# A change to a kernel

A Trainium2 kernel in raw Bass. Each change is traced through the code before it is run; then its result is given, and at the end why.

## The inputs

From the reference program:

~~~python
kernel_name = 'mk_vit_tower_d4_tok_img512_r4_fbfe20'
~~~

The reference program's inputs, by name, type and shape:

~~~text
x: float32 [64, 3, 96, 96]
L0_tok_w: float32 [128, 768]
L0_tok_b: float32 [128]
L0_attn_w_qkv: float32 [384, 128]
L0_attn_w_proj: float32 [128, 128]
L0_attn_b_proj: float32 [128]
L0_attn_ln_gamma: float32 [128]
L0_attn_ln_beta: float32 [128]
L0_ffn_rw: float32 [7, 128]
L0_ffn_rb: float32 [7]
L0_ffn_w1: float32 [8, 128, 512]
L0_ffn_b1: float32 [8, 512]
L0_ffn_w2: float32 [8, 512, 128]
L0_ffn_b2: float32 [8, 128]
L1_attn_W_in: float32 [128, 772]
L1_attn_conv_w: float32 [512, 4]
L1_attn_conv_b: float32 [512]
L1_attn_dt_bias: float32 [4]
L1_attn_A_log: float32 [4]
L1_attn_D_skip: float32 [4]
L1_attn_gnorm_w: float32 [256]
L1_attn_W_out: float32 [256, 128]
L1_attn_n1_g: float32 [128]
L1_attn_n1_b: float32 [128]
L1_attn_ffn_w1: float32 [128, 512]
L1_attn_ffn_b1: float32 [512]
L1_attn_ffn_w2: float32 [512, 128]
L1_attn_ffn_b2: float32 [128]
L1_attn_n3_g: float32 [128]
L1_attn_n3_b: float32 [128]
L1_ffn_Wr: float32 [128, 8]
L1_ffn_br: float32 [8]
L1_ffn_W1: float32 [8, 128, 512]
L1_ffn_b1: float32 [8, 512]
L1_ffn_W2: float32 [8, 512, 128]
L1_ffn_b2: float32 [8, 128]
L2_attn_WQ: float32 [8, 128, 64]
L2_attn_WV: float32 [8, 128, 64]
L2_attn_WU: float32 [512, 128]
L2_ffn_Wg: float32 [128, 8]
L2_ffn_W1: float32 [8, 128, 256]
L2_ffn_b1: float32 [8, 256]
L2_ffn_W2: float32 [8, 256, 128]
L2_ffn_b2: float32 [8, 128]
L3_attn_wq: float32 [8, 64, 16]
L3_attn_wk: float32 [8, 64, 16]
L3_attn_wv: float32 [8, 64, 16]
L3_attn_wo: float32 [128, 512]
L3_attn_gamma: float32 [128]
L3_attn_beta: float32 [128]
L3_ffn_r_w1: float32 [128, 32]
L3_ffn_r_b1: float32 [32]
L3_ffn_r_w2: float32 [32, 3]
L3_ffn_r_b2: float32 [3]
L3_ffn_wq0: float32 [128, 128]
L3_ffn_wk0: float32 [128, 128]
L3_ffn_wv0: float32 [128, 128]
L3_ffn_wo0: float32 [128, 128]
L3_ffn_wq1: float32 [128, 128]
L3_ffn_wk1: float32 [128, 64]
L3_ffn_wv1: float32 [128, 64]
L3_ffn_wo1: float32 [128, 128]
L3_ffn_wq2: float32 [128, 128]
L3_ffn_wk2: float32 [128, 16]
L3_ffn_wv2: float32 [128, 16]
L3_ffn_wo2: float32 [128, 128]
~~~

## The kernel

This version passes the check below. Parts that the changes do not touch are left out, as marked.

~~~python
from contextlib import ExitStack, contextmanager
import numpy as np
import concourse.bass as bass
from concourse import mybir
F32 = mybir.dt.float32
BF16 = mybir.dt.bfloat16
F32R = mybir.dt.float32r
ALU = mybir.AluOpType
ACT = mybir.ActivationFunctionType
AX = mybir.AxisListType.X
BATCH = 64
S = 36
# ... lines 13 to 16 left out
P = TB * S
G = -(-BATCH // TB)
# ... lines 19 to 27 left out
def steps(eng, step, depth, count=G):
# ... lines 29 to 31 left out
    with eng.Fori(0, (count - first) // 2) as j:
# ... lines 33 to 38 left out
def at_least(eng, sem, value):
    if not isinstance(value, int) or value > 0:
        eng.wait_ge(sem, value)
# ... lines 42 to 52 left out
    def sem(name):
        made.append((again or stack).enter_context(nc.semaphore(f"{prefix}_{name}")))
        return made[-1]
# ... lines 56 to 73 left out
def patch_phase(nc, m, io):
    with ExitStack() as ctx:
        sem = ctx.enter_context(semaphores(nc, m, "tok"))
# ... lines 77 to 91 left out
        def _(sp):
            sp.dma_start(tokw[:, :], io["tokw"]).then_inc(w_loaded, 16)
            for n, (c, k) in enumerate(CHUNKS):
# ... lines 95 to 124 left out
        def _(act):
            act.dma_start(m.const[:, :], io["const"]).then_inc(c_loaded, 16)
            act.dma_start(m.cols[:, :], io["cols"]).then_inc(b_loaded, 16)
            for n, (c, k) in enumerate(CHUNKS):
# ... lines 129 to 132 left out
            for n, (c, k) in enumerate(CHUNKS):
# ... lines 134 to 140 left out
        def _(dve):
            for n, (c, k) in enumerate(CHUNKS):
# ... lines 143 to 157 left out
    def tensor(self, pe):
        pass
    def scalar(self, act):
        pass
# ... lines 162 to 181 left out
    def tensor(self, pe):
        pe.wait_ge(self.loaded, 32)
        pe.matmul(self.m.bank[0][:, 0:256], self.f_in[:, 0:128], self.f_in[:, 128:384], start=True, stop=True).then_inc(self.psum, 1)
        for tile in range(2):
            for c in range(4):
                mm = pe.matmul(self.m.bank[1][:, tile * 128:(tile + 1) * 128],
                               self.f_in[:, 640 + c * 256 + tile * 128:640 + c * 256 + (tile + 1) * 128],
                               self.f_in[:, 1664 + c * 128:1664 + (c + 1) * 128], start=(c == 0), stop=(c == 3))
        mm.then_inc(self.psum, 1)
    def scalar(self, act):
        act.wait_ge(self.psum, 1)
        act.activation(self.wqk[:, 0, 256:512], self.m.bank[0][:, 0:256], ACT.Copy).then_inc(self.copied, 1)
        act.wait_ge(self.psum, 2)
        act.activation(self.wo[:, :, :].rearrange("p t d -> p (t d)"), self.m.bank[1][:, 0:2 * D], ACT.Copy).then_inc(self.copied, 1)
# ... lines 196 to 199 left out
class Mixture:
    def __init__(self, nc, m, ctx, sem, name, io, bias, func, experts, chunks, gates, room, lead, aside=None):
# ... lines 202 to 205 left out
        self.m, self.bias, self.func, self.experts, self.chunks, self.lead = m, bias, func, experts, chunks, lead
        self.w, self.b1, self.b2, self.router = (io[f"{name}_w1"], io[f"{name}_w2"]), io[f"{name}_b1a"], io[f"{name}_b2t"], io[f"{name}_router"]
        self.nb = len(BLOCKS)
        self.last = experts * self.nb
        self.ring = (lead + 1) * chunks
        self.w_loaded, self.w_high, self.w_split = ([sem(f"{s}{k}") for k in range(2)] for s in ("w_loaded", "w_high", "w_split"))
        self.r_loaded, self.b_loaded = sem("r_loaded"), sem("b_loaded")
        self.r_high, self.r_split = sem("r_high"), sem("r_split")
        self.x_stats, self.x_steps, self.xn_ready = sem("x_stats"), sem("x_steps"), sem("xn_ready")
        self.xt_psum, self.x_high, self.x_split = sem("xt_psum"), sem("x_high"), sem("x_split")
        self.lg_psum, self.lg_part, self.lg_ready = sem("lg_psum"), sem("lg_part"), sem("lg_ready")
        self.hid_psum, self.hid_full, self.hid_high, self.hid_low = sem("hid_psum"), sem("hid_full"), sem("hid_high"), sem("hid_low")
        self.y_psum, self.y_used, self.summed = sem("y_psum"), sem("y_used"), sem("summed")
        self.gs_ready, self.gt_psum, self.gt_ready, self.g_stored = sem("gs_ready"), sem("gt_psum"), sem("gt_ready"), sem("g_stored")
        self.g_loaded, self.lazied = [sem(f"g_loaded{k}") for k in range(4)], sem("lazied")
        self.back_psum, self.h_done = sem("back_psum"), sem("h_done")
        n = chunks * 128
        self.ws = [sb(f"ws{k}", [128, n]) for k in range(2)]
        self.wp = [sb(f"wp{k}", [128, 2, 2, n], F32R) for k in range(2)]
        self.b1s, self.b2s = sb("b1s", [128, experts * chunks]), sb("b2s", [128, experts])
# ... lines 226 to 232 left out
        self.gated_y = room[:, 4 * 512:6 * 512].rearrange("p (c k) -> p c k", c=2)
# ... lines 234 to 244 left out
    def gate_used(self, k):
        if k >= 2 * self.nb:
            return self.y_used, k + 1
        return (self.y_used, self.nb + k // 2 + 1) if k % 2 else (self.lazied, k // 2 + 1)
    def sync(self, sp):
# ... lines 250 to 274 left out
        for e in range(2, self.experts):
            if e + 1 < self.experts:
# ... lines 277 to 289 left out
    def split_down(self, pool, e):
        pool.wait_ge(self.w_loaded[1], (e + 1) * 16)
        if e > 1:
            pool.wait_ge(self.y_psum, (e - 1) * self.nb)
        self.split(pool, e, 1)
    def split(self, pool, e, k):
        high, low = self.wp[k][:, e % 2, 0, :], self.wp[k][:, e % 2, 1, :]
        pool.tensor_tensor(high, self.ws[k][:, :], self.m.one.broadcast_to([128, self.chunks * 128]), ALU.mult).then_inc(self.w_high[k], 1)
        pool.wait_ge(self.w_high[k], e + 1)
        pool.tensor_tensor(low, self.ws[k][:, :], high, ALU.subtract).then_inc(self.w_split[k], 1)
# ... lines 300 to 315 left out
    def high(self, act, g, psum, turned):
        act.wait_ge(self.xt_psum, turned)
        act.activation(self.xp[:, 0, g * P:(g + 1) * P], psum, ACT.Copy).then_inc(self.x_high, 1)
    def low(self, dve, g, psum, copied):
# ... lines 320 to 335 left out
    def up(self, pe, i):
        e, n, t0, w = self.block(i)
        if n == 0:
            pe.wait_ge(self.w_split[0], e + 1)
        if e == 0:
            pe.wait_ge(self.x_split, self.groups_in((t0 + w) // 128))
        for c in range(self.chunks):
            q = i * self.chunks + c
            at_least(pe, self.hid_full, q - 3)
            for a, b in PARTS:
                mm = pe.matmul(self.m.quad_bank[:, q % 4, 0:w], self.wp[0][:, e % 2, a, c * 128:(c + 1) * 128],
                               self.xp[:, b, t0:t0 + w], start=((a, b) == PARTS[0]), stop=((a, b) == PARTS[-1]))
            mm.then_inc(self.hid_psum, 1)
    def down(self, pe, i):
        e, n, t0, w = self.block(i)
        if n == 0:
            pe.wait_ge(self.w_split[1], e + 1)
        at_least(pe, self.y_used, i - 1)
        for c in range(self.chunks):
            q = i * self.chunks + c
            pe.wait_ge(self.hid_high, q + 1)
            for a in range(2):
                pe.matmul(self.y_bank(i)[:, 0:w], self.wp[1][:, e % 2, a, c * 128:(c + 1) * 128], self.hi[:, q % self.ring, 0:w],
                          start=(c == 0 and a == 0), stop=False)
        for c in range(self.chunks):
            q = i * self.chunks + c
            pe.wait_ge(self.hid_low, q + 1)
            mm = pe.matmul(self.y_bank(i)[:, 0:w], self.wp[1][:, e % 2, 0, c * 128:(c + 1) * 128], self.lo[:, q % self.ring, 0:w],
                           start=False, stop=(c == self.chunks - 1))
        mm.then_inc(self.y_psum, 1)
# ... lines 366 to 374 left out
    def gelu_high(self, act, i, c):
# ... lines 376 to 378 left out
        at_least(act, self.y_psum, i - self.lead)
        act.activation(self.hi[:, q % self.ring, 0:w], self.full[:, q % 4, 0:w], ACT.Copy).then_inc(self.hid_high, 1)
    def hidden(self, act, i):
        for c in range(self.chunks):
            self.gelu(act, i, c)
            if c:
                self.gelu_high(act, i, c - 1)
        self.gelu_high(act, i, self.chunks - 1)
    def lows(self, dve, i):
        e, n, t0, w = self.block(i)
        for c in range(self.chunks):
            q = i * self.chunks + c
            dve.wait_ge(self.hid_high, q + 1)
            at_least(dve, self.y_psum, i - self.lead)
            dve.tensor_tensor(self.lo[:, q % self.ring, 0:w], self.full[:, q % 4, 0:w], self.hi[:, q % self.ring, 0:w],
                              ALU.subtract).then_inc(self.hid_low, 1)
    def raw(self, dve, n):
# ... lines 396 to 398 left out
        dve.wait_ge(self.y_psum, n + 1)
        dve.tensor_scalar(self.sums[:, t0:t0 + w], self.y_bank(n)[:, 0:w], self.b2s[:, 0:1], None, ALU.add).then_inc(self.y_used, 1)
    def take_gates(self, eng, e, n):
        k = self.gate_at(e, n)
        eng.wait_ge(self.g_loaded[k % 4], 16 * (k // 4 + 1))
        return k
    def lazy(self, pool, n):
        _, _, t0, w = self.block(n)
        k = self.take_gates(pool, 0, n)
        pool.wait_ge(self.y_used, n + 1)
        x = self.sums[:, t0:t0 + w]
        pool.tensor_tensor(x, x, self.gb[:, k % 4, 0:w], ALU.mult).then_inc(self.lazied, 1)
    def gated(self, dve, i):
        e, n, t0, w = self.block(i)
        k = self.take_gates(dve, e, n)
        dve.wait_ge(self.y_psum, i + 1)
        if i - 2 >= self.nb:
# ... lines 416 to 430 stand in the diff
        both = psum[:, 0:(end - first) * 16].rearrange("p (g a e) -> p g a e", a=2, e=8)
        dve.tensor_tensor(lg, both[:, :, 0, :], self.bias.unsqueeze(1).broadcast_to([128, end - first, 8]), ALU.add).then_inc(self.lg_part, 1)
        dve.wait_ge(self.lg_part, part)
        dve.tensor_tensor(lg, lg, both[:, :, 1, :], ALU.add).then_inc(self.lg_ready, 1)
    def gpsimd(self, pool):
        for e in range(1, self.experts):
            self.split_up(pool, e)
            self.split_down(pool, e)
            for n in range(self.nb if e == 2 else 0):
# ... lines 440 to 445 stand in the diff
            pe.wait_ge(self.gs_ready, 1)
            for k in range(2):
                mm = pe.transpose(m.bank[1][0:4 * NT, k * 128:(k + 1) * 128], self.gs[:, 4 * k:4 * k + 4, :].rearrange("p e t -> p (e t)"), m.ident[:, :])
            mm.then_inc(self.gt_psum, 1)
        def back(j):
            c, k = CHUNKS[j]
            pe.wait_ge(self.summed, self.last - 2 * nb + min(nb, -(-(c + k) * P // 512)))
            at_least(pe, self.h_done, j - 1)
            for g in range(k):
                tokens = min(P, NT * 128 - (c + g) * P)
                mm = pe.transpose(m.bank[j % 2][0:tokens, g * D:(g + 1) * D], self.sums[:, (c + g) * P:(c + g) * P + tokens], m.ident[:, :])
            mm.then_inc(self.back_psum, 1)
        for i in range(downs, self.last):
            if ups <= i + self.lead < self.last:
                self.up(pe, i + self.lead)
            self.down(pe, i)
            if i == 1 + self.lead:
                turn_gates()
            if i == nb and self.aside is not None:
                pe.wait_ge(self.gt_ready, 1)
                self.aside.tensor(pe)
            if i > self.last - nb:
                back(i - (self.last - nb) - 1)
        for j in range(nb - 1, len(CHUNKS)):
            keep_busy(pe, m, m.quad_bank[:, 0, :], 1)
            back(j)
    def scalar(self, act, done):
        for i in range(done, self.last):
            self.hidden(act, i)
            if i == 1 + 2 * self.lead:
                act.wait_ge(self.gt_psum, 1)
                act.activation(self.gT[:, :, :].rearrange("p a k -> p (a k)"), self.m.bank[1][0:4 * NT, 0:256], ACT.Copy).then_inc(self.gt_ready, 1)
            if i == self.nb + self.lead and self.aside is not None:
                self.aside.scalar(act)
    def vector(self, dve, done):
        m, nb = self.m, self.nb
        def finish(j):
            c, k = CHUNKS[j]
            dve.wait_ge(self.back_psum, j + 1)
            full = k if (c + k) * P <= NT * 128 else k - 1
            h = m.H[:, c * D:(c + full) * D]
            ins = dve.tensor_tensor(h, h, m.bank[j % 2][0:P, 0:full * D], ALU.add)
            if full < k:
                rows = NT * 128 - (c + full) * P
                h = m.H[0:rows, (c + full) * D:(c + k) * D]
                ins = dve.tensor_tensor(h, h, m.bank[j % 2][0:rows, full * D:k * D], ALU.add)
            ins.then_inc(self.h_done, 1)
        dve.wait_ge(self.lg_ready, 2)
        self.gates_first(dve)
        for i in range(self.last):
            e, n = divmod(i, nb)
            if done <= i + self.lead < self.last:
                self.lows(dve, i + self.lead)
            if e == 0:
                self.raw(dve, n)
                if n < len(self.gates_last):
                    self.gates_last[n](dve)
                if n == len(self.gates_last) - 1:
                    dve.drain()
# ... lines 505 to 518 stand in the diff
def attention_phase(nc, m, name, w, hd=HD, ending="add", early=None, follow=None, channel_stats=None):
    row = SLOT if hd == HD else hd
    heads_tile = 128 // row
    spare = row >= hd + TB
    used = hd + TB if spare else hd
    tiles = NH // heads_tile
# ... lines 525 to 529 left out
    joined = lambda eng, step, depth: [step(t, t % 2) for t in range(G + 8)]
# ... lines 531 to 533 left out
    with ExitStack() as ctx:
        sem = ctx.enter_context(semaphores(nc, m, name))
# ... lines 536 to 557 left out
        y_psum = sem("y_psum")
# ... lines 559 to 603 left out
        mix = follow(nc, m, ctx, lambda n: sem("f_" + n), late) if follow is not None else None
# ... lines 605 to 665 left out
        def _(pe):
# ... lines 667 to 705 left out
            def step(t, par):
# ... lines 707 to 709 left out
                for i, g in enumerate(turned_in(t)):
# ... lines 711 to 727 left out
                if live(t, 5):
# ... lines 729 to 732 left out
                    elif live(t, 4):
# ... lines 734 to 742 left out
                    mm.then_inc(y_psum, 1)
# ... lines 744 to 748 left out
                if live(t, 3):
# ... lines 750 to 752 left out
                    elif live(t, 2):
# ... lines 754 to 781 left out
                if mix is not None:
                    after_step(t)
            def after_step(t):
                if t == G + 3:
# ... lines 786 to 802 stand in the diff
            def turned(g, par, half):
                act.wait_ge(pt_psum, g * 2 + half + 1)
                at_least(act, o_psum, g - 1)
                act.activation(pT[:, par, 4 * half:4 * half + 4, :].rearrange("p n j -> p (n j)"),
# ... lines 807 to 822 left out
            def step(t, par):
# ... lines 824 to 829 left out
                for i, g in enumerate(turned_in(t)):
                    mix.high(act, g, turn_at(i), turned_by(t))
# ... lines 832 to 849 left out
                for c in range(mix.chunks if mix is not None else 0):
                    if t in (G + 3, G + 5):
                        mix.gelu(act, (t - G - 3) // 2, c)
                    if t in (G + 4, G + 6):
# ... lines 854 to 861 stand in the diff
                dve.memset(v[:, :, :, hd:row].rearrange("p a n c -> p (a n) c"), 0.0)
            dve.drain().then_inc(pads_set, 1)
            if marked:
                dve.wait_ge(marks_psum, 1)
# ... lines 866 to 877 left out
            def step(t, par):
# ... lines 879 to 881 left out
                for i, g in enumerate(turned_in(t)):
                    mix.low(dve, g, turn_at(i), turned_by(t))
# ... lines 884 to 893 left out
                if live(t, 5):
                    g = t - 5
                    dve.wait_ge(y_psum, g + 1)
# ... lines 897 to 899 left out
                    elif ending == "channels":
# ... lines 901 to 905 left out
                if live(t, 4):
# ... lines 907 to 912 left out
                    dve.tensor_copy(recs[:, par, :, :].rearrange("p (t r) c -> p t r c", t=tiles),
                                    rec[:, :].rearrange("p (r t) -> p t r", t=tiles).unsqueeze(3)
# ... lines 915 to 947 left out
                if live(t, 4):
                    g = t - 4
                    dve.wait_ge(o_psum, g + 1)
                    at_least(dve, o_done, g)
                    dve.tensor_copy(recT[:, :], z_at).then_inc(o_read, 1)
# ... lines 953 to 960 stand in the diff
                mix.logits(dve, qkbank[0], early_tiles, NT, 2)
                mix.vector(dve, 2)
def wide_attention_phase(nc, m, name, io, weights, arriving, follow):
    hd, tiles, nb = 64, 4, len(CHUNKS)
    scale = hd ** -0.5
    last = G + 3
# ... lines 967 to 969 left out
    with ExitStack() as ctx:
        sem = ctx.enter_context(semaphores(nc, m, name))
# ... lines 972 to 981 left out
        o_psum, o_done, y_psum, y_done = sem("o_psum"), sem("o_done"), sem("y_psum"), sem("y_done")
# ... lines 983 to 1002 left out
        mix = follow(nc, m, ctx, lambda n: sem("f_" + n), late)
# ... lines 1004 to 1014 left out
        def _(pool):
# ... lines 1016 to 1040 left out
            for t in range(last):
# ... lines 1042 to 1057 left out
        def _(pe):
# ... lines 1059 to 1064 left out
            def project(s, n):
# ... lines 1066 to 1072 left out
                elif i > 8:
# ... lines 1074 to 1107 left out
            for t in range(last):
                if (g := group(t, 0)) is not None:
                    scores(g, 0)
                for i, g in enumerate(turned_in(t)):
# ... lines 1112 to 1124 left out
                if (g := group(t, 2)) is not None:
# ... lines 1126 to 1134 left out
                    mm.then_inc(y_psum, 1)
                if t == G:
                    pe.wait_ge(shift_ready, 2 * G)
                    pe.wait_ge(mix.lg_ready, 1)
                    mix.up(pe, 0)
# ... lines 1140 to 1159 left out
                            n = 4 * (tile // 2) + 2 * b + tile % 2
                            mm = pe.matmul(obank[hd * b:hd * (b + 1), tile * P:(tile + 1) * P], v[:, g % 2, 2 * tile + b, :], pT[:, g % 2, n, :],
                                           start=True, stop=True)
                    mm.then_inc(o_psum, 1)
# ... lines 1164 to 1171 stand in the diff
                c, k = CHUNKS[s]
                act.wait_ge(x_rstd, s + 1)
                for g in range(c, c + k):
# ... lines 1175 to 1207 left out
            for t in range(last):
# ... lines 1209 to 1213 left out
                for i, g in enumerate(turned_in(t)):
                    mix.high(act, g, turn_at(i), turned_by(t))
# ... lines 1216 to 1227 left out
                    exponentials(g, 1)
                for c in range(mix.chunks):
                    if t > G:
# ... lines 1231 to 1238 stand in the diff
                c, k = CHUNKS[s]
                arriving.add(dve, s)
                for g in range(c, c + k):
# ... lines 1242 to 1263 left out
            def divide(g, half):
# ... lines 1265 to 1268 left out
                dve.tensor_tensor(E[:, g % 2, here, :], E[:, g % 2, here, :], rec[:, g % 2, here].unsqueeze(2).broadcast_to([P, 4, P]),
# ... lines 1270 to 1282 left out
            for t in range(last):
# ... lines 1284 to 1290 left out
                for i, g in enumerate(turned_in(t)):
                    mix.low(dve, g, turn_at(i), turned_by(t))
# ... lines 1293 to 1300 left out
                if (g := group(t, 2)) is not None:
                    dve.wait_ge(y_psum, g + 1)
# ... lines 1303 to 1308 left out
                    mix.stats(dve, g)
                if t // 4 + 1 < nb:
                    odd(t // 4 + 1, 2 * (t % 4) + 1)
                if (g := group(t, 1)) is not None:
# ... lines 1313 to 1321 stand in the diff
    def then(instruction):
        count[0] += 1
        instruction.then_inc(sem, 1)
        eng.wait_ge(sem, count[0])
    return then
def first_best(dve, m, then, dst, src, tmp, top, shape):
    w = shape[-1]
    then(dve.tensor_reduce(top, src, AX, ALU.max))
    then(dve.tensor_tensor(tmp, src, top.unsqueeze(2).broadcast_to(shape), ALU.is_ge))
    then(dve.tensor_tensor(tmp, tmp, m.rank[0:shape[0], 0:w].unsqueeze(1).broadcast_to(shape), ALU.mult))
    then(dve.tensor_reduce(top, tmp, AX, ALU.max))
    then(dve.tensor_tensor(dst, tmp, top.unsqueeze(2).broadcast_to(shape), ALU.is_equal))
def tree_gates(m, sem, sb):
# ... lines 1335 to 1342 left out
    def last(dve):
# ... lines 1344 to 1347 left out
        for i in range(2):
            up = (left, right)[i][:, :, 0:1]
            for side in range(2):
                then(dve.tensor_tensor(lv1[:, :, 2 * i + side:2 * i + side + 1], up, (left, right)[side][:, :, 1 + i:2 + i], ALU.mult))
        for side in range(2):
            then(dve.tensor_tensor(gate[:, :, side:8:2], lv1[:, :, :], (left, right)[side][:, :, 3:7], ALU.mult))
    return first, middle, (last,)
def best_gates(m, sem, sb):
# ... lines 1356 to 1360 left out
    wide = lambda x: x[:, :].unsqueeze(2).broadcast_to(shape)
# ... lines 1362 to 1375 left out
    def last(dve):
# ... lines 1377 to 1381 left out
    return first, middle, (probabilities, last)
ES = 8
ROUTE = {}
for _name, _width in (("ones", 8 * G), ("full", NT), ("tile", 43), ("slot", 128), ("high", G), ("low", G)):
# ... lines 1386 to 1390 left out
        self.m, self.tiles, self.ring = m, tiles, 6
# ... lines 1392 to 1404 left out
    def add(self, dve, n):
        c, k = CHUNKS[n]
        for g in range(c, c + k):
            dve.wait_ge(self.fetched[g], 16)
            rows = BATCH * S - (G - 1) * P if g == G - 1 else P
            h = self.m.H[0:rows, g * D:(g + 1) * D]
            ins = dve.scalar_tensor_tensor(out=h, in0=self.y[0:rows, g * D:(g + 1) * D], scalar=self.gate[0:rows, g:g + 1], in1=h,
                                           op0=ALU.mult, op1=ALU.add)
        ins.then_inc(self.added, 1)
        dve.wait_ge(self.added, n + 1)
class WideWeights:
# ... lines 1416 to 1419 left out
    def begin(self, sem):
        self.loaded, self.high, self.split = sem("a1_w_loaded"), sem("a1_w_high"), sem("a1_w_split")
    def sync(self, sp):
        sp.dma_start(self.raw[:, :, :], self.io["a1_wqk"]).then_inc(self.loaded, 16)
    def scalar(self, act):
        act.wait_ge(self.loaded, 16)
        act.activation(self.parts[:, 0, :], self.raw[:, 0, :], ACT.Copy).then_inc(self.high, 1)
    def gpsimd(self, pool):
        pool.wait_ge(self.high, 1)
# ... lines 1429 to 1433 left out
def sorted_experts_phase(nc, m, name, io, func, chunks, stored, x_rows, result, aside):
    hid_n = chunks * 128
    tiles = SORTED_TILES
# ... lines 1437 to 1440 left out
    with ExitStack() as ctx:
        sem = ctx.enter_context(semaphores(nc, m, name))
        sb = lambda s, shape, dt=F32: ctx.enter_context(nc.sbuf_tensor(f"{name}_{s}", shape, dt))
        route_loaded, w_loaded = sem("route_loaded"), sem("w_loaded")
        gate_chain, shifted, exped, gate_steps = sem("gate_chain"), sem("shifted"), sem("exped"), sem("gate_steps")
        chosen, counted, sort_chain, tile_known = sem("chosen"), sem("counted"), sem("sort_chain"), sem("tile_known")
        placed, ids_made, token_psum, index_ready = sem("placed"), sem("ids_made"), sem("token_psum"), sem("index_ready")
# ... lines 1448 to 1451 left out
        y_psum, y_done = sem("y_psum"), sem("y_done")
        aside.begin(sem)
        rt = sb("rt", [128, ROUTE_WIDTH])
        const = lambda n, p=P: rt[0:p, ROUTE[n][0]:ROUTE[n][0] + ROUTE[n][1]]
# ... lines 1456 to 1469 left out
        of_tile = sb("of_tile", [P, G, tiles])
        of_id = sb("of_id", [P, G, 2, tiles], BF16)
# ... lines 1472 to 1485 left out
        wide = lambda x: x.unsqueeze(2).broadcast_to(shape)
        @block.sync
        def _(sp):
            sp.dma_start(rt[:, :], io["route"]).then_inc(route_loaded, 16)
# ... lines 1490 to 1498 left out
        def _(pool):
            def gather(j):
                b = j % XB
                if j >= XB:
# ... lines 1503 to 1512 stand in the diff
                gather(j)
                if j == XB + 2:
                    aside.gpsimd(pool)
            clear_spent(pool, m)
        @block.tensor
        def _(pe):
# ... lines 1519 to 1522 left out
            pe.wait_ge(ids_made, 2)
            for n in range(G):
                pe.wait_ge(placed, 1 + (n >= cut))
                mm = pe.matmul(m.bank[1][:, 0:2 * tiles], in_slot[:, n, :], of_id[:, n, :, :].rearrange("p a j -> p (a j)"),
# ... lines 1527 to 1532 left out
            def up(j):
                pe.wait_ge(xt_ready, j + 1)
                pe.wait_ge(staged, j + 1)
                for h in range(halves):
                    at_least(pe, hid_ready, j * halves + h - 3)
                    for c in range(2):
                        n = (2 * h + c) * 128
                        mm = pe.matmul(m.quad_bank[:, (j * halves + h) % 4, c * 128:(c + 1) * 128], w1t[:, j % 3, n:n + 128],
                                       xT[:, j % 2, :], start=True, stop=True)
                    mm.then_inc(hid_psum, 1)
            def down(j):
                pe.wait_ge(hid_ready, (j + 1) * halves)
                at_least(pe, y_done, j - 1)
                for c in range(chunks):
                    mm = pe.matmul(m.bank[j % 2][:, 0:D], hid[:, j % 2, c * 128:(c + 1) * 128], w2t[:, j % 3, c * 128:(c + 1) * 128],
                                   start=(c == 0), stop=(c == chunks - 1))
                mm.then_inc(y_psum, 1)
            turn(0)
            for j in range(tiles):
                if j + 1 < tiles:
                    turn(j + 1)
                up(j)
                if j:
                    down(j - 1)
            down(tiles - 1)
        @block.scalar
        def _(act):
# ... lines 1560 to 1562 left out
            for j in range(tiles):
                for h in range(halves):
                    act.wait_ge(hid_psum, j * halves + h + 1)
                    if h == 0:
                        at_least(act, y_psum, j - 1)
# ... lines 1568 to 1573 left out
        def _(dve):
# ... lines 1575 to 1580 left out
            dve.wait_ge(route_loaded, 16)
# ... lines 1582 to 1588 left out
            then(dve.tensor_tensor(over[:, :, :], count[:, :].unsqueeze(2).broadcast_to([P, ES, NT]),
                                   const("full").unsqueeze(1).broadcast_to([P, ES, NT]), ALU.is_gt))
# ... lines 1591 to 1596 left out
            then(dve.tensor_tensor(spot[:, :, :], spot[:, :, :], off[:, :].unsqueeze(2).broadcast_to([P, ES, G]), ALU.add))
# ... lines 1598 to 1600 left out
            dve.tensor_scalar(in_i[:, :], at_i[:, :], 127, None, ALU.bitwise_and)
            then(dve.tensor_scalar(of_i[:, :], at_i[:, :], 7, None, ALU.arith_shift_right))
            dve.tensor_copy(in_f[:, :], in_i[:, :])
            then(dve.tensor_copy(of_f[:, :], of_i[:, :]))
# ... lines 1605 to 1610 stand in the diff
            weigh(dve.tensor_reduce(top[:, :], lg, AX, ALU.max))
            dve.tensor_tensor(pr[:, :, :], lg, wide(top[:, :]), ALU.subtract).then_inc(shifted, 1)
            dve.wait_ge(token_psum, 1)
            then(dve.tensor_copy(low_id[:, :], m.bank[1][:, tiles:2 * tiles]))
            then(dve.scalar_tensor_tensor(out=ident_of[:, :], in0=m.bank[1][:, 0:tiles], scalar=64.0, in1=low_id[:, :], op0=ALU.mult, op1=ALU.add))
            dve.tensor_scalar(src[:, :], ident_of[:, :], 1.0, 0.0, ALU.subtract, ALU.max).then_inc(index_ready, 1)
            then(dve.tensor_tensor(expert[:, :, :], const("tile", 1)[:, 0:tiles].unsqueeze(2).broadcast_to([1, tiles, ES]),
                                   until[0:1, :].unsqueeze(1).broadcast_to([1, tiles, ES]), ALU.is_ge))
# ... lines 1619 to 1629 left out
            def stage(j):
                u = j % 3
                e = dve.value_load(expert_i[0:1, j:j + 1], min_val=0, max_val=ES - 1)
                at_least(dve, y_psum, j - 2)
# ... lines 1634 to 1643 left out
            def output(j):
                dve.wait_ge(y_psum, j + 1)
# ... lines 1646 to 1667 left out
class FeedForward:
    def __init__(self, nc, m, ctx, sem, io, rows, layer):
        sb = lambda s, shape, dt=F32: ctx.enter_context(nc.sbuf_tensor(f"fs_{s}", shape, dt))
        self.m, self.io, self.rows, self.layer = m, io, rows, layer
        self.nb, hid_n = len(CHUNKS), 4 * 128
# ... lines 1673 to 1676 left out
        self.hid_psum, self.hid_ready, self.y_psum, self.t_sum = sem("fs_hid_psum"), sem("fs_hid_ready"), sem("fs_y_psum"), sem("fs_t_sum")
# ... lines 1678 to 1691 left out
        self.wide = lambda row, k: m.row(row).unsqueeze(1).broadcast_to([P, k, D])
# ... lines 1693 to 1701 left out
    def store(self, sp):
        m = self.m
        for n, (c, k) in enumerate(CHUNKS):
# ... lines 1705 to 1725 left out
        nb = self.nb
# ... lines 1727 to 1730 left out
    def up(self, pe, n):
        m, layer = self.m, self.layer
        c0, k = CHUNKS[n]
        pe.wait_ge(layer.t_split, c0 + k)
        if n == 0:
            pe.wait_ge(self.w_split, 1)
            pe.wait_ge(layer.cv_ready, 4 * self.nb)
            pe.wait_ge(layer.xc_ready, G)
            pe.wait_ge(layer.decay, G)
        for c in range(4):
            i = n * 4 + c
            at_least(pe, self.hid_ready, i - 2)
            for a, b in PARTS:
                mm = pe.matmul(self.hid_bank(i)[:, 0:k * P], self.w1p[:, a, c * 128:(c + 1) * 128],
                               m.XP[:, b, c0 * P:(c0 + k) * P], start=((a, b) == PARTS[0]), stop=((a, b) == PARTS[-1]))
            mm.then_inc(self.hid_psum, 1)
    def down(self, pe, n):
        layer = self.layer
        c0, k = CHUNKS[n]
        pe.wait_ge(self.hid_ready, (n + 1) * 4)
        if n == 0:
            pe.wait_ge(self.loaded, 48)
            pe.wait_ge(layer.z_ready, G)
        if n == 1:
            pe.wait_ge(layer.ys_ready, G)
        at_least(pe, self.t_sum, n - 1)
        for g in range(k):
            for c in range(4):
                mm = pe.matmul(self.y_bank(n)[0:P, g * D:(g + 1) * D], self.hid[:, n % 2, c, g * P:(g + 1) * P],
                               self.w2s[:, c * 128:(c + 1) * 128], start=(c == 0), stop=(c == 3))
        mm.then_inc(self.y_psum, 1)
# ... lines 1762 to 1780 left out
    def tensor(self, pe, s):
        if s < self.nb:
            self.up(pe, s)
        if 0 <= s - 4 < self.nb - 1:
            self.turn(pe, s - 4)
        if s - 4 == self.nb - 2:
            self.turn(pe, s - 3)
        if 0 <= s - 1 < self.nb:
            self.down(pe, s - 1)
        if 0 <= s - 4 < self.nb:
            self.route(pe, s - 4)
# ... lines 1792 to 1798 left out
    def scalar(self, act, s):
        m, nb = self.m, self.nb
        normed = lambda n: self.norm(act, n, m.XN, m.H, self.h_scale, self.h_shift, self.h_rstd, self.xn_ready)
        residual = lambda n: self.norm(act, n, m.T[0:P, :], m.T[0:P, :], self.t_scale, self.t_shift, self.t_rstd, self.t_normed)
        if s == 0:
            act.wait_ge(self.loaded, 48)
        if 0 <= s - 4 < nb - 1:
            normed(s - 4)
        if s - 4 == nb - 2:
            normed(s - 3)
        if nb <= s < nb + 2:
            residual(s - 2)
        if s < nb:
            c0, k = CHUNKS[s]
            for c in range(4):
                i = s * 4 + c
                act.wait_ge(self.hid_psum, i + 1)
                if s > 1 and c == 0:
                    act.wait_ge(self.y_psum, s - 1)
                act.activation(self.hid[:, s % 2, c, 0:k * P], self.hid_bank(i)[:, 0:k * P], ACT.Gelu,
                               bias=self.b1s[:, c:c + 1]).then_inc(self.hid_ready, 1)
        if 0 <= s - 4 < nb:
            c, k = CHUNKS[s - 4]
            act.wait_ge(self.xt_psum, s - 3)
            act.activation(m.XT[:, c * P:(c + k) * P], self.turn_bank[:, 0:k * P], ACT.Copy).then_inc(self.xt_ready, 1)
        if 2 <= s < nb:
            residual(s - 2)
# ... lines 1826 to 1839 left out
    def vector(self, dve, s):
        m, nb = self.m, self.nb
        if 0 <= s - 2 < nb:
            c, k = CHUNKS[s - 2]
            dve.wait_ge(self.layer.scaled, 3 * (c + k))
            dve.wait_ge(self.y_psum, s - 1)
# ... lines 1846 to 1860 left out
    def logits(self, dve):
        m = self.m
        dve.wait_ge(self.lg_psum, self.nb)
        dve.tensor_tensor(m.LG[0:P, 0:G * 8].rearrange("p (g e) -> p g e", e=8), self.lg_bank[0:P, 0:G * 8].rearrange("p (g e) -> p g e", e=8),
                          m.small("br").unsqueeze(1).broadcast_to([P, G, 8]), ALU.add).then_inc(self.lg_ready, 1)
        dve.wait_ge(self.lg_ready, 1)
def state_phase(nc, m, io, taps, rows):
    nb = len(CHUNKS)
    first_fed = G
    with ExitStack() as ctx:
        sem = ctx.enter_context(semaphores(nc, m, "ss"))
# ... lines 1872 to 1882 left out
        masked, xdt_ready, mix_ready, y_psum = sem("masked"), sem("xdt_ready"), sem("mix_ready"), sem("y_psum")
# ... lines 1884 to 1926 left out
        last = first_fed + feed.steps
# ... lines 1928 to 1937 left out
        def _(pool):
# ... lines 1939 to 1942 left out
            def high(s):
                x, hi, _, k = xp_views(s)
                pool.wait_ge(xt_ready, s + 1)
                pool.tensor_tensor(hi, x, m.one.unsqueeze(2).broadcast_to([128, k * TB, S]), ALU.mult).then_inc(xp_high, 1)
            def low(s):
# ... lines 1948 to 1950 left out
            for n, (c, k) in enumerate(CHUNKS):
# ... lines 1952 to 1960 left out
            high(1)
            low(1)
            feed.split(pool)
            pool.wait_ge(w_loaded, 48)
            for t in range(last):
# ... lines 1966 to 1973 left out
                if (g := group(t, 1)) is not None:
                    pool.wait_ge(xc_ready, g + 1)
                    at_least(pool, ys_ready, g - 1)
                    pool.tensor_tensor(heads(xd[:, g % 2, :], 64), heads(xc[:, g % 2, 0:CW], 64),
                                       drow[:, :].unsqueeze(2).broadcast_to([P, NS, 64]), ALU.mult).then_inc(xd_ready, 1)
# ... lines 1979 to 1984 left out
                if t % 4 == 2 and t // 4 + 2 < nb:
                    low(t // 4 + 2)
# ... lines 1987 to 1997 left out
        def _(pe):
# ... lines 1999 to 2045 left out
            for t in range(last):
# ... lines 2047 to 2067 left out
                if (g := group(t, 2)) is not None:
# ... lines 2069 to 2075 left out
                    mm.then_inc(y_psum, 1)
# ... lines 2077 to 2092 left out
        def _(act):
# ... lines 2094 to 2137 left out
            for t in range(last):
# ... lines 2139 to 2169 left out
        def _(dve):
# ... lines 2171 to 2201 left out
            dve.tensor_tensor(m.LG[0:P, 0:G * 8].rearrange("p (g e) -> p g e", e=8), t_bank[0:P, 0:G * 8].rearrange("p (g e) -> p g e", e=8),
                              m.small("dt_bias").unsqueeze(1).broadcast_to([P, G, 8]), ALU.add).then_inc(lg_ready, 1)
# ... lines 2204 to 2217 left out
            then(dve.scalar_tensor_tensor(out=m.DTA[:, :].rearrange("p (g e) -> p g e", e=8), in0=m.DT[:, :].rearrange("p (g e) -> p g e", e=8),
                                          scalar=-1.0, in1=a_exp[:, :].unsqueeze(1).broadcast_to([P, G, 8]), op0=ALU.mult, op1=ALU.mult))
            for t in range(last):
                if t and (at := tile(t - 1)) is not None:
                    gated(*at)
                if (g := group(t, 0)) is not None:
                    at_least(dve, seg_psum, g - 1)
                    dve.tensor_tensor(cum[:, g % 2, :, :], m.upto.unsqueeze(1).broadcast_to([P, NS, P]),
                                      m.DTA[:, g * 8:g * 8 + NS].unsqueeze(2).broadcast_to([P, NS, P]), ALU.mult).then_inc(cum_ready, 1)
# ... lines 2227 to 2233 left out
                if (g := group(t, 1)) is not None:
# ... lines 2235 to 2237 left out
                    at_least(dve, y_psum, g - 1)
                    dve.tensor_tensor(heads(xdt[:, g % 2, :], 64), heads(xc[:, g % 2, 0:CW], 64),
                                      m.DT[:, g * 8:g * 8 + NS].unsqueeze(2).broadcast_to([P, NS, 64]), ALU.mult).then_inc(xdt_ready, 1)
                    dve.wait_ge(decay, g + 1)
                    dve.wait_ge(masked, g + 1)
                    dve.tensor_tensor(M[:, g % 2, :, :], L[:, :, :], cbm[:, :].unsqueeze(1).broadcast_to([P, NS, P]), ALU.mult).then_inc(mix_ready, 1)
# ... lines 2244 to 2249 left out
                if (g := group(t, 2)) is not None:
                    dve.wait_ge(y_psum, g + 1)
# ... lines 2252 to 2286 left out
    def add(self, dve, g):
        for n in range(self.parts):
            if g * P < (n + 1) * self.part <= (g + 1) * P:
                dve.bn_stats(self.bn6[:, n, :], self.m.YT[:, n * self.part:(n + 1) * self.part])
# ... lines 2291 to 2297 left out
def routes_phase(nc, m, channels, raw_rows, rows):
    B = G * TB
    with ExitStack() as ctx:
        sem = ctx.enter_context(semaphores(nc, m, "rt", m.kept))
# ... lines 2302 to 2313 left out
        const = lambda n, p=B: m.rw[0:p, RW[n][0]:sum(RW[n])]
# ... lines 2315 to 2328 left out
        wide = lambda x: x[:, :].unsqueeze(2).broadcast_to([B, 1, SETS])
# ... lines 2330 to 2343 left out
        def _(pool):
# ... lines 2345 to 2348 left out
            for n, (c, k) in enumerate(CHUNKS):
# ... lines 2350 to 2360 left out
        def _(pe):
            keep_busy(pe, m, m.bank[3], 2)
            for n, (c, k) in enumerate(CHUNKS):
# ... lines 2364 to 2369 left out
            for n, (c, k) in enumerate(CHUNKS):
# ... lines 2371 to 2388 left out
        def _(act):
            act.wait_ge(affine_ready, 1)
            for n, (c, k) in enumerate(CHUNKS):
                y = m.YT[:, c * P:(c + k) * P]
                act.activation(y, y, ACT.Relu, scale=bn_scale[:, :], bias=bn_shift[:, :]).then_inc(relued, 1)
            for n, (c, k) in enumerate(CHUNKS):
# ... lines 2395 to 2405 left out
        def _(dve):
# ... lines 2407 to 2413 left out
            for n, (c, k) in enumerate(CHUNKS):
# ... lines 2415 to 2440 left out
            then(dve.tensor_tensor(over[:, :, :], totals.unsqueeze(2).broadcast_to([B, SETS, G]),
                                   const("full").unsqueeze(1).broadcast_to([B, SETS, G]), ALU.is_gt))
# ... lines 2443 to 2449 left out
            then(dve.tensor_tensor(passed[:, :, :], const("group", 1).unsqueeze(2).broadcast_to([1, NG, SETS]),
                                   until[0:1, :].unsqueeze(1).broadcast_to([1, NG, SETS]), ALU.is_ge))
# ... lines 2452 to 2461 left out
def routed_attention_phase(nc, m, name, io, rows, stored, out):
    scale = HD ** -0.5
    tiles, heads_tile = 2, 4
# ... lines 2465 to 2467 left out
    with ExitStack() as ctx:
        sem = ctx.enter_context(semaphores(nc, m, name))
# ... lines 2470 to 2484 left out
        y_psum, y_done = sem("y_psum"), sem("y_done")
# ... lines 2486 to 2507 left out
        on = lambda t, k: live(t, k, NG)
# ... lines 2509 to 2511 left out
        def _(sp):
# ... lines 2513 to 2518 left out
            for j in range(NG + 3):
                load(j, wqk, io[name + "_wqk"], wqk_loaded, qk_psum, 512)
                load(j - 1, wv, io[name + "_wv"], wv_loaded, v_psum, 128)
                load(j - 3, wo, io[name + "_wo"], wo_loaded, y_psum, 256)
# ... lines 2523 to 2552 left out
        def _(pe):
# ... lines 2554 to 2572 left out
            def step(t, par):
# ... lines 2574 to 2588 left out
                if on(t, 3):
# ... lines 2590 to 2593 left out
                    elif on(t, 2):
# ... lines 2595 to 2599 left out
                    mm.then_inc(y_psum, 1)
# ... lines 2601 to 2609 left out
                if on(t, 1):
# ... lines 2611 to 2613 left out
                    elif on(t, 0):
# ... lines 2615 to 2673 left out
        def _(dve):
# ... lines 2675 to 2688 left out
            def step(t, par):
# ... lines 2690 to 2693 left out
                if on(t, 3):
                    g = t - 3
                    dve.wait_ge(y_psum, g + 1)
# ... lines 2697 to 2699 left out
                if on(t, 2):
# ... lines 2701 to 2706 left out
                    dve.tensor_copy(recs[:, par, :, :].rearrange("p (t r) c -> p t r c", t=tiles),
                                    rec[:, :].rearrange("p (r t) -> p t r", t=tiles).unsqueeze(3)
# ... lines 2709 to 2714 left out
                if on(t, 2):
# ... lines 2716 to 2720 left out
                    at_least(dve, y_psum, g)
# ... lines 2722 to 2734 left out
        m.const = ctx.enter_context(nc.sbuf_tensor("const", list(io["const"].shape), F32))
# ... lines 2736 to 2769 left out
        m.before = m.bconst[0:P, 9 * P + 128:10 * P + 128]
# ... lines 2771 to 2794 left out
def qk_tiles(wq, wk):
    z = np.zeros((128, 2, 2, 4, SLOT), wq.dtype)
    for i, w in enumerate((wq, wk)):
# ... lines 2798 to 2803 left out
def laid_out(a):
# ... lines 2805 to 2814 left out
    const = np.zeros((128, 134 + 2 * P), f)
# ... lines 2816 to 2876 left out
    fill("high", ids // 64)
    fill("low", ids % 64)
# ... lines 2879 to 2942 left out
~~~

## The check

Each version is built for the chip and then run in the instruction-level simulator with its race detector on. The run must end, and the outputs must be finite and agree with the reference within bounds. A version can fail by a data race, a semaphore race, a deadlock, NaN or inf, wrong values, a read of memory that it has not written, or a refusal by the build. The simulator fills memory that was never written with NaN and refuses most reads of bytes that still belong to an earlier tile. The race detector takes semaphore waits and drains, with what follows from them, as order. Queue order serves between TensorE's matmuls and transposes, except in the row-tile case below; on another engine it does not order a compute instruction's write after an earlier compute instruction's read, whatever the distance. It also counts as data races, when nothing orders them, two engines on one PSUM bank and 32-partition quadrant, reads included; two matmuls from different row tiles of one tiling mode into one bank and quadrant; and two Pool instructions in which different Q7 cores both read or both write the same 16 partitions, the cores being counted from each operand's start partition. A wait on an engine's compute instruction covers its earlier compute instructions. Most reads of SBUF or PSUM bytes last written under another tensor's name are refused, padding included.

## Change 1, to the kernel above

~~~diff
--- before.py
+++ after.py
@@ -416,15 +416,15 @@
             dve.wait_ge(self.summed, i - 2 - self.nb + 1)
         dve.scalar_tensor_tensor(out=self.gated_y[:, i % 2, 0:w], in0=self.y_bank(i)[:, 0:w], scalar=self.b2s[:, e:e + 1],
                                  in1=self.gb[:, k % 4, 0:w], op0=ALU.add, op1=ALU.mult).then_inc(self.y_used, 1)
-    def add(self, dve, i):
+    def add(self, eng, i):
         e, n, t0, w = self.block(i)
-        dve.wait_ge(self.y_used, i + 1)
+        eng.wait_ge(self.y_used, i + 1)
         if e == 1:
-            dve.wait_ge(self.lazied, n + 1)
+            eng.wait_ge(self.lazied, n + 1)
         else:
-            dve.wait_ge(self.summed, i - 2 * self.nb + 1)
+            eng.wait_ge(self.summed, i - 2 * self.nb + 1)
         x = self.sums[:, t0:t0 + w]
-        dve.tensor_tensor(x, x, self.gated_y[:, i % 2, 0:w], ALU.add).then_inc(self.summed, 1)
+        eng.tensor_tensor(x, x, self.gated_y[:, i % 2, 0:w], ALU.add).then_inc(self.summed, 1)
     def logits(self, dve, psum, first, end, part):
         dve.wait_ge(self.lg_psum, end)
         lg = self.m.LG[:, first * 8:end * 8].rearrange("p (g e) -> p g e", e=8)
@@ -440,6 +440,8 @@
                 self.lazy(pool, n)
             if self.aside is not None and e > 2:
                 self.aside.piece(pool, e - 3)
+        for n in range(self.nb):
+            self.add(pool, self.last - self.nb + n)
     def tensor(self, pe, ups, downs):
         m, nb = self.m, self.nb
         def turn_gates():
@@ -505,14 +507,10 @@
                     dve.tensor_copy(self.gs[:, :, :].rearrange("p e t -> p t e"), m.GATE[:, :].rearrange("p (t e) -> p t e", e=8)).then_inc(self.gs_ready, 1)
                 continue
             self.gated(dve, i)
-            if i > nb and e < self.experts - 1:
+            if nb < i <= (self.experts - 1) * nb:
                 self.add(dve, i - 1)
-            if e == self.experts - 1:
-                if n == 0:
-                    self.add(dve, i - 1)
-                self.add(dve, i)
-                if n > 1:
-                    finish(n - 2)
+            if e == self.experts - 1 and n > 1:
+                finish(n - 2)
         for j in range(nb - 2, len(CHUNKS)):
             finish(j)
         dve.wait_ge(self.h_done, len(CHUNKS))
@@ -786,17 +784,20 @@
                     pe.wait_ge(exps, 2 * G)
                     pe.wait_ge(mix.lg_ready, 1)
                     mix.up(pe, 0)
+                if t == G + 4:
+                    mix.up(pe, 1)
                 if t == G + 5:
                     mix.route(pe, early_tiles, 14, qkbank[0], early_tiles)
-                    mix.up(pe, 1)
+                    mix.down(pe, 0)
                 if t == G + 6:
                     mix.route(pe, 14, 16, qkbank[0], early_tiles)
-                    mix.down(pe, 0)
+                    mix.up(pe, 2)
                 if t == G + 7:
                     mix.route(pe, 16, NT, qkbank[0], early_tiles)
+                    mix.down(pe, 1)
             run(pe, step, depth)
             if mix is not None:
-                mix.tensor(pe, 2, 1)
+                mix.tensor(pe, 3, 2)
         @block.scalar
         def _(act):
             act.wait_ge(pads_set, 1)
@@ -854,8 +855,9 @@
                         mix.gelu_high(act, (t - G - 4) // 2, c)
             run(act, step, depth)
             if mix is not None:
+                mix.hidden(act, 2)
                 mix.gates_middle(act, mix.lg_ready)
-                mix.scalar(act, 2)
+                mix.scalar(act, 3)
         @block.vector
         def _(dve):
             if row > hd:
@@ -953,8 +955,8 @@
                     dve.wait_ge(o_read, g + 1)
                     at_least(dve, y_psum, g)
                     dve.tensor_tensor(oT[:, :], o_at, recT[:, :], ALU.mult).then_inc(o_done, 1)
-                if mix is not None and t in (G + 5, G + 7):
-                    mix.lows(dve, (t - G - 5) // 2)
+                if mix is not None and t in (G + 4, G + 6):
+                    mix.lows(dve, (t - G - 4) // 2)
             run(dve, step, depth)
             dve.wait_ge(y_done, G)
             if mix is not None:
@@ -1164,8 +1166,11 @@
                 if t == G:
                     mix.route(pe, early_tiles, 16, pbank, early_tiles)
                     mix.up(pe, 1)
+                if t == G + 1:
+                    mix.up(pe, 2)
+                    mix.down(pe, 0)
             mix.route(pe, 16, NT, pbank, early_tiles)
-            mix.tensor(pe, 2, 0)
+            mix.tensor(pe, 3, 1)
         @block.scalar
         def _(act):
             def chunk_norm(s):
@@ -1231,8 +1236,9 @@
                         mix.gelu_high(act, t - G - 1, c)
                     if G <= t < G + 2:
                         mix.gelu(act, t - G, c)
+            mix.hidden(act, 2)
             mix.gates_middle(act, mix.lg_ready)
-            mix.scalar(act, 2)
+            mix.scalar(act, 3)
         @block.vector
         def _(dve):
             def statistics(s):
@@ -1313,9 +1319,9 @@
                     dve.wait_ge(o_psum, g + 1)
                     at_least(dve, y_psum, g)
                     dve.tensor_copy(oT[:, :], obank[:, 0:tiles * P]).then_inc(o_done, 1)
-            mix.lows(dve, 0)
+                if t > G:
+                    mix.lows(dve, t - G - 1)
             mix.logits(dve, pbank, early_tiles, NT, 2)
-            mix.lows(dve, 1)
             mix.vector(dve, 2)
 def chained(eng, sem):
     count = [0]
@@ -1503,10 +1509,6 @@
                     pool.wait_ge(xt_psum, j - XB + 1)
                 pool.indirect_dma_start(out=xs[:, b, :], out_offset=None, in_=x_rows[:, :],
                                         in_offset=bass.IndirectOffsetOnAxis(ap=src[:, j:j + 1], axis=0)).then_inc(gathered[b], 16)
-            pool.wait_ge(route_loaded, 16)
-            pool.wait_ge(tile_known, 1)
-            for a, n in enumerate(("high", "low")):
-                pool.tensor_tensor(of_id[:, :, a, :], of_tile[:, :, :], const(n).unsqueeze(2).broadcast_to([P, G, tiles]), ALU.mult).then_inc(ids_made, 1)
             pool.wait_ge(stored, 16 * len(CHUNKS))
             pool.wait_ge(index_ready, 1)
             for j in range(tiles):
@@ -1605,6 +1607,9 @@
             each = lambda x, n: x[:, :].unsqueeze(2).broadcast_to([P, G, n])
             line = lambda n, w: const(n)[:, 0:w].unsqueeze(1).broadcast_to([P, G, w])
             dve.tensor_tensor(of_tile[:, :, :], each(of_f, tiles), line("tile", tiles), ALU.is_equal).then_inc(tile_known, 1)
+            dve.wait_ge(tile_known, 1)
+            for a, n in enumerate(("high", "low")):
+                dve.tensor_tensor(of_id[:, :, a, :], of_tile[:, :, :], const(n).unsqueeze(2).broadcast_to([P, G, tiles]), ALU.mult).then_inc(ids_made, 1)
             for a, b in ((0, cut), (cut, G)):
                 dve.tensor_tensor(in_slot[:, a:b, :], in_f[:, a:b].unsqueeze(2).broadcast_to([P, b - a, 128]),
                                   const("slot").unsqueeze(1).broadcast_to([P, b - a, 128]), ALU.is_equal).then_inc(placed, 1)
~~~

### Trace

1. The hunks in order.
 - `Mixture.add`: parameter renamed to `eng`; same waits on `y_used`, `lazied`, `summed`; same operands `sums`, `gated_y`.
 - `Mixture.gpsimd`: after the expert loop, Pool runs `add` for the last `nb` blocks.
 - `Mixture.vector`: DVE now adds blocks up to `last-nb-1` only; `finish(n-2)` stays.
 - Attention PE: up(1) at G+4, down(0) at G+5, up(2) at G+6, down(1) at G+7, then `tensor(pe, 3, 2)`.
 - Attention ACT: `hidden(act, 2)` before `gates_middle`, then `scalar(act, 3)`.
 - Attention DVE: `lows` at G+4 and G+6 instead of G+5 and G+7.
 - Wide PE: up(2), down(0) at t = G+1; `tensor(pe, 3, 1)`. Wide ACT: `hidden(act, 2)`, `scalar(act, 3)`. Wide DVE: `lows(0)`, `lows(1)` inside the loop for t > G.
 - Sorted experts: the `of_id` products move from Pool to DVE, with the Pool waits on `route_loaded` and `tile_known` removed.

2. `add` on Pool. Operands are `sums` and `gated_y` (a view of `room`), both already used by Pool or DVE as SBUF: `lazy` multiplies `sums` on Pool, and `gated_y` comes from `room[:, 4*512:6*512]`. Is `room` PSUM? `scalar_tensor_tensor` writes it and `y_bank(i)` is the PSUM input; the old `add` read it next to `sums`. The line that creates `room` is left out. A 3-D view of 6*512 columns or more (12 KiB in fp32) with `y_bank` beside it does not settle the space by itself. `quad_bank` and `bank` are the named PSUM objects, and the passing phase uses q/k, pt, o and y banks as well, so `room` reads as an SBUF scratch area. That remains an unseen line.

3. The order of Pool's adds against DVE's. Let nb = 5 and experts = 8, so last = 40 (CHUNKS of four groups, G = 16 or 18, gives about five blocks; 18 tiles of 128 make 2304 tokens, 4.5 blocks of 512). DVE: for i = nb, gated(5), no add. For i = 6, gated(6), add(5). For i = 35, `nb < 35 <= 35`, so gated(35), add(34). For i = 36..39, gated only. Adds 5..34 on DVE, 35..39 on Pool: every block once. Pool's add(35) waits `y_used >= 36` and `summed >= 35-10+1 = 26`, the count after add(30), which last wrote the same columns. Block 30 is at index 25 of `summed`, so 26 is right.

4. Does `summed` become a semaphore race with two incrementers? DVE raises it to 30 (adds 5..34). Pool's add(35) waits only on `summed >= 26` and `y_used >= 36`. `y_used` 36 comes from gated(35) on DVE, issued before add(34) in the code (`self.gated(dve, i)` precedes `self.add(dve, i - 1)`). So Pool can increment `summed` for block 35 while DVE's add(34) has not finished. Counts 30 and 31 may then come in either order. Who waits on values that either can meet?
 - DVE `gated(36)`: `i - 2 >= nb`, wait `summed >= 36-2-5+1 = 30`, meant for add(34), the last reader of `gated_y[:, 0]`. Before this wait, adds 5..33 give 29, and the 30th can be add(34) or Pool's add(35).
 - Pool's next add(36) waits `summed >= 27`.
 - PE `back(0)` waits `summed >= 40 - 10 + min(5, ...) = 31`.

5. Follow the wait of 30. Pool's add(35) may issue once gated(35) completes. DVE's add(34) follows gated(35) and waits `y_used >= 35` and `summed >= 34-10+1 = 25`, both met. add(34) and add(35) therefore run concurrently on two engines, and neither waits for the other. The increments are unordered; the wait `summed >= 30` on DVE can be met by add(35) on Pool with add(34) unfinished. Does DVE's own order close it? gated(36) overwrites `gated_y[:, 0]`, read by add(34); on a non-TensorE engine queue order does not order a write after an earlier read. So the wait is the only cover, and it can be met by another increment.

6. Is there a hidden chain that orders add(34) before Pool's add(35)? Pool's waits: `lazied` (not for e = 7), `y_used >= 36` and `summed >= 26`. Before these, Pool's `split_down(7)` waits `y_psum >= 30`, which is the PE's down(29). PE's down(35) needs `y_used >= 34`. None depends on add(34). gated(35) itself waits `summed >= 35-2-5+1 = 29`, covering add(33). So Pool starts add(35) with `summed` known at 29, add(34) outstanding. Changing nb to another value of 2 or more does not alter this: add(last-nb) on Pool needs only gated(last-nb), and DVE's add(last-nb-1) is issued after it.

7. The same for the remaining waits. gated(37) waits 31, meant for add(35): 31 means both add(34) and add(35), or add(35) and add(36) with add(34) out; add(36) needs gated(36). If gated(36) passed on add(35) alone, add(36) can bring 31 with add(34) pending. `back(0)` wanting 31 is the same: it reads columns of block 35 and possibly others, and its count could be met by different increments. Only counts above that are ordered by Pool's own sequence.

8. Attention's pipelining. PE: up(0) at G+3, up(1) at G+4; ACT gelu(0) at G+3, gelu_high(0) at G+4, gelu(1) at G+5, gelu_high(1) at G+6. up(1) waits `hid_full >= q-3` for q = chunks..2*chunks-1. With chunks = 4 (the ring is `(lead+1)*chunks`), up(1) needs `hid_full` 1..4, supplied by gelu(0) in ACT's step G+3. down(0) needs `hid_high` of block 0 (G+4 on ACT) and `hid_low` from lows(0), now at DVE's G+4. `lead` is left out; with `tensor(pe, 3, 2)` the loop runs `i + lead` from 3, so lead 1 here and 2 in the wide phase would give first ups = 3 and i + lead = 3 in one case and 1 + 2 = 3 in the other. Both line up. `vector(dve, 2)` runs lows for i + lead >= 2, so block 2 is taken in the loop. ACT's hidden(2) needs `y_psum >= 2 - lead`: down(0), issued at G+5. No cycle appears.

9. Does the route at G+5 clash with down(0)? Route writes `qkbank[0]` and down writes `y_bank(0)`, a left-out line; `y_bank(i)` against the attention's own banks cannot be seen. down(0) at G+5 comes after the last y step there (live(t, 5) with g = G-1 is at t = G+4), one step later. up(1) at G+4 follows `exps >= 2*G` and writes `quad_bank`, as up(0) does.

10. Wide: DVE lows(0) at t = G+1 and lows(1) at G+2 stand before `logits`; PE's route(16..NT) follows down(0), which needs lows(0). ACT gelu_high(0) runs at G+1. These meet.

11. Sorted experts: DVE waits `route_loaded` 16 before, and now `tile_known >= 1` before reading `of_tile`; both `of_id` writes raise `ids_made` to 2, and PE's `pe.wait_ge(ids_made, 2)` stands. Pool no longer reads them; `index_ready` follows token_psum. Closed.

12. Weighing: the step 4 to 6 fault is a wait on `summed` that increments of two engines can meet with no order between them, present on every schedule in the sense that the detector sees unordered increments. The data race on `gated_y[:, 0]` follows from the same gap; the semaphore fault stands at the wait itself, before the overwriting write. The forecast is a semaphore race on `summed`, at the hand-over from DVE to Pool.

Verdict before the run: it fails with a semaphore race (chance of passing: 8 in 100).

### Result

The version failed with a semaphore race.

~~~text
SemaphoreRace: DVE (I-7292) waits for semaphore $181 a0_f_summed >= 30, which can be met by DVE (I-7276) (incremented it to 30) and also by Pool (I-988) (incremented it to 31): on hardware the wait may pass after either.
~~~

## Trying a fix

Steps 4 to 6 found this fault. The message's `a0_f_summed >= 30` is `gated(36)` in DVE; the increment to 30 is `add(34)`, and Pool's to 31 is `add(35)`. Pool needs one wait for all DVE adds, `last - 2 * nb`, before its own.

~~~diff
--- before.py
+++ after.py
@@ -441,4 +441,5 @@
             if self.aside is not None and e > 2:
                 self.aside.piece(pool, e - 3)
+        pool.wait_ge(self.summed, self.last - 2 * self.nb)
         for n in range(self.nb):
             self.add(pool, self.last - self.nb + n)
~~~

DVE adds blocks nb to last - nb - 1, so it alone can bring `summed` to 30, and Pool's 31 is then ordered after the counted increments. No cycle arises: `add(34)` waits for nothing that Pool's tail produces, and `gated(37)` is the first to need 31. The last five adds keep their places in the count. The risk is a second fault in the moved `up`, `down` and `lows` calls, whose banks and the wide phase's `y_bank` are left out. Chance of passing: 72 in 100.

The patched version passed the check.

The run confirms that one wait at the hand-over clears the race; the patched version was not run on a chip. It cures the fault and gives up only the overlap of `add(34)` with Pool's first add. No run tested the moved `up`, `down`, `lows` and `of_id` hunks alone. The forecast's "`gated(37)` is the first to need 31" is false: `back(0)` also waits for 31, and PE issues it before down(37), which `gated(37)` needs.

## Why change 1 failed

The deciding rule is the check's: two unordered increments must not each be able to meet the same wait without the other. An uncounted increment is safe once it is ordered after the wait, or after the increments that the wait counted. Before the change one engine, DVE, made every `add`, and its order supplied that.

Chip harm is unclear. An early pass would let gated(36) overwrite the `gated_y` half that add(34) reads, but both are DVE instructions in program order. The Trainium skill's TensorE page ("TensorE: Matmul & The Clock Gate") calls the VectorE queue strict FIFO, and its VectorE page ("VectorE: DVE Perf Modes") describes a drain after each operation, yet the latter also says that an operation which is not held starts earlier. Harm on a chip is therefore neither shown nor excluded here.

The trace in hindsight. Steps 4 to 6 decided it.

Step 3 is false in "G = 16 or 18": with BATCH 64 and S 36, TB = 4 gives P = 144, above 128 partitions, no TB gives 18, and TB = 3 gives G = 22. The count of blocks does not come from CHUNKS either, since the code has `self.nb = len(BLOCKS)`. The 4.5 blocks stand.

Step 7 is false where it lets add(35) and add(36) bring 31 with add(34) pending. Pool's add(36) waits for `y_used >= 37`, which gated(36) raises after add(34) in DVE's order, and under the check a wait on an engine's compute instruction covers its earlier compute instructions. So 31 always means the thirty DVE adds and add(35), which is what gated(37) and `back(0)` need, and "The same for the remaining waits" is false. Counts above 31 are ordered in the same way, so its last sentence, which sets those counts apart from 31, is false too.

Steps 2, 8 and 9 rested on left-out lines or guesses; the patched version keeps those hunks, so the check accepts them. It also shows no `gated_y` race of the kind named in step 12, since its count of 30 includes add(34).

To carry over. When part of a chain of counted steps moves to a second engine that increments the same semaphore, check at the hand-over whether the first engine's last increment is ordered before the second engine's first, and which waits name that count.
